# A change to a kernel

A Trainium2 kernel in raw Bass. Each change is traced through the code before it is run; then its result is given, and at the end why.

## The inputs

The reference program's inputs, by name, type and shape:

~~~text
x: float32 [16, 512, 128]
adj: float32 [16, 512, 512]
nodemask: float32 [16, 512]
L0_gnn_weight: float32 [256, 128]
L0_gnn_bias: float32 [128]
L1_gnn_weight: float32 [5, 128, 128]
L1_gnn_w_ih: float32 [384, 128]
L1_gnn_w_hh: float32 [384, 128]
L1_gnn_b_ih: float32 [384]
L1_gnn_b_hh: float32 [384]
~~~

## The kernel

This version passes the check below. Parts that the changes do not touch are left out, as marked.

~~~python
from contextlib import ExitStack
import concourse.bass as bass
from concourse import mybir
ALU = mybir.AluOpType
ACT = mybir.ActivationFunctionType
F32 = mybir.dt.float32
F32R = mybir.dt.float32r
P = 128
LAYERS = 5
LN_EPS = 1e-5
ROW_EPS = 1e-8
UNITS = ((0, 0), (1, 2), (2, 4), (0, 1), (1, 3))
# ... lines 13 to 31 left out
        unit is not None and unit[1] in layers
# ... lines 33 to 36 left out
class Window:
    def __init__(self, batches, first, trip=None):
        self.batches, self.first, self.trip = batches, first, trip
# ... lines 40 to 69 left out
        after = (self, slot + 1) if slot + 1 < SLOTS else (Window(self.batches, self.first + 1, self.trip), 0)
# ... lines 71 to 76 left out
    def prepares(self):
        return -1 <= self.first < self.batches - 1
    def finishes(self):
        return 3 <= self.first < self.batches + 3
    def ramps(self):
        return self.first < 2
# ... lines 83 to 89 stand in the diff
        return self.value(lambda n: count(self.batches, n, slot, layers))
    def carried(self, slot):
        return self.units(slot, range(LAYERS - 1))
    def turned(self, slot):
        return self.units(slot, range(1, LAYERS))
    def until_made(self, slot, layers=range(LAYERS)):
# ... lines 96 to 100 left out
    def prepared(self, each, k):
        return self.value(lambda n: each * (n + 1) + k)
# ... lines 103 to 113 left out
def program(nc, x, xt, adj, adjt, mask, w0, b0, wlt, wiht, whht, gru_b, out):
    B, N, D = x.shape
    C = N // P
    G = 3
    assert D == P and N == 512 and wlt.shape[0] == LAYERS and B >= 6
    with ExitStack() as ctx:
        def sb(name, shape, dtype=F32):
            return ctx.enter_context(nc.sbuf_tensor(name, shape, dtype))
        def bank(name):
            return ctx.enter_context(nc.psum_tensor(name, [P, 512], F32))
        def sem(name):
            return ctx.enter_context(nc.semaphore(name))
        ident = sb("ident", [P, P])
        zeros = sb("zeros", [P, P])
        minus_half = sb("minus_half", [P, C])
        first_sigmoid = sb("first_sigmoid", [P, C])
        mask_cols = sb("mask_cols", [P, B * C])
        bias0 = sb("bias0", [P, D])
        gru_bias = sb("gru_bias", [P, 2 * G])
        bih_cols, bhh_cols = gru_bias[:, 0:G], gru_bias[:, G:2 * G]
        rz_bias = sb("rz_bias", [P, 2])
        w0_in = sb("w0_in", [P, 2 * D])
        w0_hi = sb("w0_hi", [P, 2 * D], F32R)
        w0_lo = sb("w0_lo", [P, 2 * D], F32R)
        wih_t = sb("wih_t", [P, G * D])
        whh_t = sb("whh_t", [P, G * D])
        wl_t = sb("wl_t", [P, LAYERS, D])
        whh_hi = sb("whh_hi", [P, G * D], F32R)
        whh_lo = sb("whh_lo", [P, G * D], F32R)
        wc_hi = sb("wc_hi", [P, LAYERS, G * D], F32R)
# ... lines 144 to 152 stand in the diff
        h_hi = [sb(f"h_hi{i}", [P, N], F32R) for i in range(LAYERS)]
        h_lo = [sb(f"h_lo{i}", [P, N], F32R) for i in range(LAYERS)]
        adjt_hi = sb("adjt_hi", [P, C, N], F32R)
        adjt_lo = sb("adjt_lo", [P, C, N], F32R)
        xt_hi = sb("xt_hi", [P, N], F32R)
        xt_lo = sb("xt_lo", [P, N], F32R)
        y_hi = sb("y_hi", [P, C, D], F32R)
        y_lo = sb("y_lo", [P, C, D], F32R)
        own = sb("own", [P, C, D])
        sum_of = sb("sum_of", [P, C, N])
        mean_t = sb("mean_t", [P, N])
        row_sum = sb("row_sum", [P, C])
        row_eps = sb("row_eps", [P, C])
        row_inv = sb("row_inv", [P, C])
        pre1 = sb("pre1", [P, C, D])
        stats1 = sb("stats1", [P, C, 6])
        mv1 = sb("mv1", [P, C, 2])
        var1 = sb("var1", [P, C])
        rstd1 = sb("rstd1", [P, C])
        x1 = sb("x1", [P, C, D])
        tok_hi = sb("tok_hi", [P, N], F32R)
        tok_lo = sb("tok_lo", [P, N], F32R)
# ... lines 175 to 185 left out
        cent2 = sb("cent2", [P, C, D])
        y_out = sb("y_out", [P, C, D])
        ps_tok = bank("ps_tok")
        ps_hn, ps_r, ps_z, ps_in = bank("ps_hn"), bank("ps_r"), bank("ps_z"), bank("ps_in")
        ps_b = [bank(f"ps_b{i}") for i in range(3)]
# ... lines 191 to 196 stand in the diff
        s_xt_in = sem("s_xt_in")
# ... lines 198 to 204 stand in the diff
        s_xt_hi = sem("s_xt_hi")
        s_xt_lo = sem("s_xt_lo")
        s_adjt_hi = sem("s_adjt_hi")
        s_adjt_lo = sem("s_adjt_lo")
        s_row_sum = sem("s_row_sum")
        s_rinv = sem("s_rinv")
        s_xw = sem("s_xw")
        s_y_hi = sem("s_y_hi")
        s_own = sem("s_own")
        s_nsum = sem("s_nsum")
        s_nsum_out = sem("s_nsum_out")
        s_nsum_tok = sem("s_nsum_tok")
        s_mixed = sem("s_mixed")
        s_pre1 = sem("s_pre1")
        s_stats1 = sem("s_stats1")
        s_mv1 = sem("s_mv1")
        s_var1 = sem("s_var1")
        s_rstd1 = sem("s_rstd1")
        s_x1 = sem("s_x1")
        s_x1_kept = sem("s_x1_kept")
        s_x1_hi = sem("s_x1_hi")
        s_x1_lo = sem("s_x1_lo")
        s_x1t = sem("s_x1t")
        s_h0 = sem("s_h0")
        s_h0_hi = sem("s_h0_hi")
        s_h0_lo = sem("s_h0_lo")
        s_edges = sem("s_edges")
# ... lines 232 to 234 left out
        s_agg = sem("s_agg")
# ... lines 236 to 254 left out
        s_var2 = sem("s_var2")
        s_rstd2 = sem("s_rstd2")
        s_cent2 = sem("s_cent2")
        s_out = sem("s_out")
# ... lines 259 to 271 stand in the diff
            def load_xt(b):
                sp.dma_start(xt_in[:], xt[b]).then_inc(s_xt_in, 16)
            def load_adjt(b):
                sp.dma_start(adjt_in[:], adjt[b].rearrange("(c p) m -> p c m", p=P)).then_inc(s_adjt_in, 16)
            def load_x(b):
                sp.dma_start(x_in[:], x[b].rearrange("(c p) d -> p c d", p=P)).then_inc(s_x_in, 16)
# ... lines 278 to 295 stand in the diff
                    y = x1 if w.first == B + 2 else y_out
                    sp.dma_start(out[w.batch(3)].rearrange("(c p) d -> p c d", p=P), y[:]).then_inc(s_stored, 16)
                if w.loads():
# ... lines 299 to 308 stand in the diff
            for n in range(B - 2, B + 3):
                window(Window(B, n))
            sp.wait_ge(s_stored, 16 * (B + 1))
        @block.gpsimd
        def _(pool):
            pool.sem_inc(s_cent2, 1)
            nc.gpsimd.memset(zeros[:], 0.0).then_inc(s_const, 1)
            nc.gpsimd.memset(minus_half[:], -0.5).then_inc(s_const, 1)
            pool.wait_ge(s_const, 2)
            nc.gpsimd.affine_select(out=ident[:], in_=zeros[:], compare_op=ALU.not_equal, fill=1.0, base=0,
                                    pattern=[[-1, P]], channel_multiplier=1).then_inc(s_const, 1)
# ... lines 320 to 327 stand in the diff
                def rstd1_of_batch():
                    pool.wait_ge(s_var1, w.prepared(1, 1))
                    nc.gpsimd.tensor_tensor(rstd1[:], var1[:], minus_half[:], ALU.pow).then_inc(s_rstd1, 1)
                def last_norm():
                    var, rstd = (var1, rstd1) if w.first == B + 2 else (var2, rstd2)
# ... lines 333 to 345 left out
                for slot in range(SLOTS):
# ... lines 347 to 368 left out
                    if slot == 4 and w.prepares() and not w.ramps():
                        pool.wait_ge(s_h0_hi, w.prepared(1, 1))
                        nc.gpsimd.tensor_tensor(h_lo[0][:], h[0][:], raw(h_hi[0][:]),
                                                ALU.subtract).then_inc(s_h0_lo, 1)
                    if w.unit(slot):
                        pool.wait_ge(s_z, w.units(slot + 1))
# ... lines 375 to 415 stand in the diff
                def h0_of_batch():
                    act.wait_ge(s_x1t, w.prepared(1, 1))
                    evacuate(h[0][:], ps_b[1][:]).then_inc(s_h0, 1)
                def h0_hi_of_batch():
                    act.wait_ge(s_h0, w.prepared(1, 1))
# ... lines 421 to 423 left out
                for slot in range(SLOTS):
                    made = w.unit_before(slot)[1] + 1 if w.unit_before(slot) else None
# ... lines 426 to 431 left out
                    if w.unit(slot):
                        act.wait_ge(s_agg, w.units(slot + 1))
                        evacuate(agg_hi[:], ps_tok[:]).then_inc(s_agg_hi, 1)
                    if w.prepares():
                        if slot == 0 and w.makes_parts():
# ... lines 437 to 458 stand in the diff
                                     x1[:].rearrange("p c d -> p (c d)")).then_inc(s_x1_kept, 1)
                    if w.next_turned(slot):
                        v, s = w.next_turned(slot)
                        act.wait_ge(s_tok, v.turned(s + 1))
                        evacuate(tok_hi[:], ps_tok[:]).then_inc(s_tok_hi, 1)
                    if w.unit_before(slot) and made < LAYERS:
                        act.wait_ge(s_h, w.units(slot))
# ... lines 466 to 488 stand in the diff
                    if w.prepares() and slot == 4:
                        if w.ramps():
                            h0_of_batch()
                        h0_hi_of_batch()
                    if w.unit(slot):
                        act.wait_ge(s_z_sum, w.units(slot + 1))
                        if w.first > 0 or slot > 0:
                            act.wait_ge(s_h, w.units(slot))
                        nc.scalar.activation(z_gate[:], ps_z[:], ACT.Sigmoid, bias=rz_bias[:, 1:2]).then_inc(s_z, 1)
                    if w.prepares():
# ... lines 499 to 571 stand in the diff
                    if w.first < B + 2:
                        dve.wait_ge(s_cent2, w.freed())
                    b = w.batch(3)
                    for c in range(C):
                        last = nc.vector.scalar_tensor_tensor(
# ... lines 577 to 604 left out
                for slot in range(SLOTS):
# ... lines 606 to 609 left out
                    if slot == 0 and 0 <= w.first < 3:
                        dve.wait_ge(s_h0_hi, w.young(1, 1))
                        low_part(h_lo[0][:], h[0][:], h_hi[0][:]).then_inc(s_h0_lo, 1)
                    if w.prepares():
                        if slot == 0 and w.makes_parts():
                            xt_lo_of_batch()
# ... lines 616 to 642 stand in the diff
                    if w.unit_before(slot):
                        dve.wait_ge(s_n, w.units(slot))
                        nc.vector.scalar_tensor_tensor(out=ps_in[:], in0=z_gate[:], scalar=1.0, in1=ps_in[:],
                                                       op0=ALU.subtract, op1=ALU.mult).then_inc(s_zm1n, 1)
                    if w.unit(slot):
                        dve.wait_ge(s_agg_hi, w.units(slot + 1))
                        low_part(agg_lo[:], ps_tok[:], agg_hi[:]).then_inc(s_agg_lo, 1)
# ... lines 650 to 661 stand in the diff
                    if w.unit_before(slot):
# ... lines 663 to 684 stand in the diff
                        moments2()
                        if w.first == B + 2:
                            v = Window(B, B + 1)
                            dve.wait_ge(s_stored, v.freed(16))
# ... lines 689 to 698 left out
                    if w.prepares():
                        if slot == 0 and w.makes_parts():
                            xw_parts(0)
                        if slot == 1:
                            dve.wait_ge(s_rinv, w.prepared(2, 1))
                            nc.vector.reciprocal(row_inv[:], row_eps[:]).then_inc(s_rinv, 1)
                            if not w.ramps():
                                if w.first >= 3:
# ... lines 707 to 721 stand in the diff
            def turn(dst, src):
                return nc.tensor.transpose(dst, src, ident[:])
            def split_product(dst, lhs_hi, lhs_lo, rhs_hi, rhs_lo, start, stop):
# ... lines 725 to 764 stand in the diff
                ring = [pe.snap(w.batch(back) % RING) if w.first - back >= 0 else None for back in range(3)]
                def edges_from(c, back):
                    return edges[:, bass.ds(ring[back], 1), c, :].rearrange("p o m -> p (o m)")
                def state_products(slot):
                    layer = w.unit(slot)[1]
# ... lines 770 to 776 stand in the diff
                    own = w.home(slot)
                    if w.first > 0 or slot > 0:
                        pe.wait_ge(s_rhn, w.units(slot))
                    gate(ps_hn, 2, h_hi[own], h_lo[own], whh_hi, whh_lo, True, True)
# ... lines 781 to 784 left out
                def last_state():
# ... lines 786 to 788 left out
                    for c in range(C):
                        last = turn(ps_b[1][:, c * P:(c + 1) * P], h[LAYERS][:, c * P:(c + 1) * P])
                    last.then_inc(s_last, 1)
                for slot in range(SLOTS):
                    unit = w.unit(slot)
                    layer = w.unit(slot)[1] if w.unit(slot) else None
# ... lines 795 to 801 stand in the diff
                            pe.wait_ge(s_tok_lo, w.turned(slot + 1))
                        for c in range(C):
                            nc.tensor.matmul(ps_tok[:], tok_hi[:, c * P:(c + 1) * P], edges_from(c, unit[0]),
                                             start=c == 0, stop=False)
                        if layer == 0:
                            pe.wait_ge(s_x1_lo, w.young(1, 1))
                        for c in range(C):
# ... lines 809 to 824 stand in the diff
                        state_products(slot)
                    if slot == 1 and w.idles():
                        last_state()
                    if w.prepares() and slot == 4 and not w.ramps():
# ... lines 829 to 831 left out
                    if w.next_turned(slot):
# ... lines 833 to 835 left out
                        for c in range(C):
                            last = turn(ps_tok[:, c * P:(c + 1) * P], h[t][:, c * P:(c + 1) * P])
                        last.then_inc(s_tok, 1)
# ... lines 839 to 852 stand in the diff
                        gate(ps_z, 1, agg_hi, agg_lo, wi_hi, wi_lo, False, True).then_inc(s_z_sum, 1)
                        if w.first > 0 or slot > 0:
                            pe.wait_ge(s_h, w.units(slot))
                        gate(ps_in, 2, agg_hi, agg_lo, wi_hi, wi_lo, True, True).then_inc(s_in_sum, 1)
# ... lines 857 to 868 stand in the diff
    import numpy as _np
    import concourse.bacc as _bacc
    from concourse import mybir as _mybir
    from concourse.bass_utils import run_bass_kernel_spmd as _run
    x, adj, nodemask = _np.asarray(x), _np.asarray(adj), _np.asarray(nodemask)
# ... lines 874 to 896 left out
~~~

## The check

Each version is built for the chip and then run in the instruction-level simulator with its race detector on. The run must end, and the outputs must be finite and agree with the reference within bounds. A version can fail by a data race, a semaphore race, a deadlock, NaN or inf, wrong values, a read of memory that it has not written, or a refusal by the build. The simulator fills memory that was never written with NaN and refuses most reads of bytes that still belong to an earlier tile.

## Change 1, to the kernel above

~~~diff
--- before.py
+++ after.py
@@ -83,7 +83,7 @@
     def leads(self):
         return self.first < 1
     def makes_parts(self):
-        return self.prepares() and self.first != 0
+        return self.prepares() and self.first > 0
     def loads(self):
         return -1 <= self.first < self.batches - 2
     def units(self, slot, layers=range(LAYERS)):
@@ -144,9 +144,12 @@
         wc_lo = sb("wc_lo", [P, LAYERS, G * D], F32R)
         adj_in = sb("adj_in", [P, C, N])
         adjt_in = sb("adjt_in", [P, C, N])
+        second_adj = sb("second_adj", [P, C, N])
+        second_adjt = sb("second_adjt", [P, C, N])
         xt_in = sb("xt_in", [P, N])
         x_in = sb("x_in", [P, C, D])
         RING, KEPT = 4, 4
+        WARM = 16
         edges = sb("edges", [P, RING, C, N], F32R)
         x1_kept = sb("x1_kept", [P, KEPT, C, D])
         h = [sb(f"h{i}", [P, N]) for i in range(LAYERS + 1)]
@@ -191,6 +194,7 @@
         s_small = sem("s_small")
         s_bias0 = sem("s_bias0")
         s_weights = sem("s_weights")
+        s_whh_in = sem("s_whh_in")
         s_adj_in = sem("s_adj_in")
         s_adjt_in = sem("s_adjt_in")
         s_x_in = sem("s_x_in")
@@ -198,7 +202,13 @@
         s_stored = sem("s_stored")
         s_const = sem("s_const")
         s_w0 = sem("s_w0")
+        s_first_adjt = [sem(f"s_first_adjt{j}") for j in range(C)]
+        s_first_adj = [sem(f"s_first_adj{c}") for c in range(C)]
+        s_first_y = sem("s_first_y")
+        s_second_adjt = sem("s_second_adjt")
+        s_second_adj = sem("s_second_adj")
         s_whh = sem("s_whh")
+        s_rz = sem("s_rz")
         s_w_prod = sem("s_w_prod")
         s_wc_hi = sem("s_wc_hi")
         s_wc_lo = sem("s_wc_lo")
@@ -259,13 +269,13 @@
         def raw(ap):
             return ap.bitcast(F32)
         def all_windows(window, eng):
-            for n in range(-1, 3):
+            for n in range(3):
                 window(Window(B, n))
             with eng.Fori(0, B - 4) as trip:
                 window(Window(B, 3, trip))
             for n in range(B - 1, B + 3):
                 window(Window(B, n))
-        product_bank = (ps_hn, ps_in, ps_tok, ps_r, ps_z)
+        product_bank = (ps_tok, ps_in, ps_hn, ps_r, ps_z)
         block = ctx.enter_context(nc.Block())
         @block.sync
         def _(sp):
@@ -278,18 +288,31 @@
             def load_adj(b):
                 sp.dma_start(adj_in[:], adj[b].rearrange("(c p) m -> p c m", p=P)).then_inc(s_adj_in, 16)
             sp.sem_inc(s_stored, 16)
-            load_xt(0)
             sp.dma_start(w0_in[:].rearrange("p (k d) -> p k d", k=2),
                          w0.rearrange("(k p) d -> p k d", p=P)).then_inc(s_w0, 16)
-            load_adjt(0)
-            load_adj(0)
+            load_xt(0)
+            for j in range(C):
+                sp.dma_start(adjt_in[:, j, :], adjt[0][j * P:(j + 1) * P, :]).then_inc(s_first_adjt[j], 16)
+            for c in range(C):
+                sp.dma_start(adj_in[:, c, :], adj[0][c * P:(c + 1) * P, :]).then_inc(s_first_adj[c], 16)
+            sp.sem_inc(s_adjt_in, 2 * 16)
+            sp.sem_inc(s_adj_in, 2 * 16)
+            sp.dma_start(wih_t[:], wiht).then_inc(s_weights, 16)
+            sp.dma_start(wl_t[:], wlt.rearrange("l p d -> p l d")).then_inc(s_weights, 16)
             load_x(0)
+            sp.dma_start(whh_t[:], whht).then_inc(s_whh_in, 16)
+            sp.wait_ge(s_xt_lo, 1)
+            load_xt(1)
+            sp.dma_start(second_adjt[:], adjt[1].rearrange("(c p) m -> p c m", p=P)).then_inc(s_second_adjt, 16)
+            sp.dma_start(second_adj[:], adj[1].rearrange("(c p) m -> p c m", p=P)).then_inc(s_second_adj, 16)
+            sp.wait_ge(s_pre1, 1)
+            load_x(1)
             def window(w):
                 if w.loads():
                     b = w.batch(-2)
                     sp.wait_ge(s_xt_lo, w.prepared(1, 1))
                     load_xt(b)
-                    sp.wait_ge(s_adjt_lo, w.prepared(C, C))
+                    sp.wait_ge(s_adjt_lo, w.prepared(C, C) if w.first > 0 else C)
                     load_adjt(b)
                 if w.finishes():
                     sp.wait_ge(s_out, w.finished(1, 1))
@@ -299,10 +322,10 @@
                     b = w.batch(-2)
                     sp.wait_ge(s_pre1, w.prepared(1, 1))
                     load_x(b)
-                    sp.wait_ge(s_row_sum, w.prepared(C, C))
-                    sp.wait_ge(s_edges, w.prepared(C, C))
+                    sp.wait_ge(s_row_sum, w.prepared(C, C) if w.first > 0 else C)
+                    sp.wait_ge(s_edges, w.prepared(C, C) if w.first > 0 else C)
                     load_adj(b)
-            for n in range(-1, 3):
+            for n in range(3):
                 window(Window(B, n))
             with sp.Fori(0, B - 5) as trip:
                 window(Window(B, 3, trip))
@@ -320,8 +343,19 @@
             pool.dma_start(bias0[:], b0.partition_broadcast(P)).then_inc(s_bias0, 16)
             pool.dma_start(gru_bias[:], gru_b).then_inc(s_small, 16)
             pool.dma_start(mask_cols[:], mask).then_inc(s_small, 16)
+            def first():
+                pool.wait_ge(s_whh, 1)
+                nc.gpsimd.tensor_tensor(whh_lo[:], whh_t[:], raw(whh_hi[:]), ALU.subtract).then_inc(s_whh, 1)
+                pool.wait_ge(s_var1, 1)
+                nc.gpsimd.tensor_tensor(rstd1[:], var1[:], minus_half[:], ALU.pow).then_inc(s_rstd1, 1)
+                pool.wait_ge(s_xt_hi, 2)
+                nc.gpsimd.tensor_tensor(xt_lo[:], xt_in[:], raw(xt_hi[:]), ALU.subtract).then_inc(s_xt_lo, 1)
+                for j in range(C):
+                    pool.wait_ge(s_adjt_hi, C + j + 1)
+                    nc.gpsimd.tensor_tensor(adjt_lo[:, j, :], second_adjt[:, j, :], raw(adjt_hi[:, j, :]),
+                                            ALU.subtract).then_inc(s_adjt_lo, 1)
             def window(w):
-                def adjt_lo_of(j, w=w):
+                def adjt_lo_of(j):
                     pool.wait_ge(s_adjt_hi, w.prepared(C, j + 1))
                     nc.gpsimd.tensor_tensor(adjt_lo[:, j, :], adjt_in[:, j, :], raw(adjt_hi[:, j, :]),
                                             ALU.subtract).then_inc(s_adjt_lo, 1)
@@ -375,41 +409,63 @@
                         nc.gpsimd.tensor_tensor(z_h[:], z_gate[:], h[own][:], ALU.mult).then_inc(s_zh, 1)
                     if slot == w.end_slot() and w.finishes() and not w.prepares() and not w.idles():
                         last_norm()
-                    if slot == 1 and w.first == -1:
-                        adjt_lo_of(0, Window(B, 0))
-                        adjt_lo_of(1, Window(B, 0))
                     if slot == 3 and w.leads():
                         rstd1_of_batch()
-                    if slot == 4 and w.first == -1:
-                        adjt_lo_of(2, Window(B, 0))
-                        adjt_lo_of(3, Window(B, 0))
+            first()
             all_windows(window, pool)
         @block.scalar
         def _(act):
             act.wait_ge(s_const, 2)
             nc.scalar.activation(first_sigmoid[:], minus_half[:], ACT.Sigmoid)
-            act.dma_start(wih_t[:], wiht).then_inc(s_weights, 16)
-            act.dma_start(wl_t[:], wlt.rearrange("l p d -> p l d")).then_inc(s_weights, 16)
-            act.dma_start(whh_t[:], whht).then_inc(s_weights, 16)
             def evacuate(dst, src):
                 return nc.scalar.activation(dst, src, ACT.Copy)
-            def weights():
+            def y_hi_of(half, made):
+                act.wait_ge(s_xw, made)
+                evacuate(y_hi[:, 2 * half:2 * half + 2, 0:D],
+                         ps_b[half][:].rearrange("p (c k d) -> p c k d", c=2, k=2)[:, :, 1, :]).then_inc(s_y_hi, 1)
+            def row_sum_of(c, of):
+                nc.scalar.activation(sum_of[:, c, :], of[:, c, :], ACT.Copy,
+                                     accum_out=row_sum[:, c:c + 1]).then_inc(s_row_sum, 1)
+            def first():
+                act.wait_ge(s_w0, 16)
+                evacuate(w0_hi[:], w0_in[:]).then_inc(s_w0, 1)
+                act.wait_ge(s_xt_in, 16)
+                evacuate(xt_hi[:], xt_in[:]).then_inc(s_xt_hi, 1)
+                for half in range(2):
+                    for j in (2 * half, 2 * half + 1):
+                        act.wait_ge(s_first_adjt[j], 16)
+                        evacuate(adjt_hi[:, j, :], adjt_in[:, j, :]).then_inc(s_adjt_hi, 1)
+                    y_hi_of(half, half + 1)
+                for c in range(C):
+                    if c == C - 1:
+                        act.wait_ge(s_nsum, 1)
+                        evacuate(mean_t[:], ps_b[2][:]).then_inc(s_nsum_out, 1)
+                    act.wait_ge(s_first_adj[c], 16)
+                    row_sum_of(c, adj_in)
+                act.wait_ge(s_whh_in, 16)
+                evacuate(whh_hi[:], whh_t[:]).then_inc(s_whh, 1)
                 for l in range(LAYERS):
                     act.wait_ge(s_w_prod, l + 1)
                     evacuate(wc_hi[:, l, :], product_bank[l][:, 0:G * D]).then_inc(s_wc_hi, 1)
+                act.wait_ge(s_xt_in, 32)
+                evacuate(xt_hi[:], xt_in[:]).then_inc(s_xt_hi, 1)
+                act.wait_ge(s_second_adjt, 16)
+                for j in range(C):
+                    evacuate(adjt_hi[:, j, :], second_adjt[:, j, :]).then_inc(s_adjt_hi, 1)
+                act.wait_ge(s_x1, C)
+                evacuate(tok_hi[:], x1[:].rearrange("p c d -> p (c d)")).then_inc(s_x1_hi, 1)
+                act.wait_ge(s_x1t, 1)
+                evacuate(h[0][:], ps_b[1][:]).then_inc(s_h0, 1)
+                act.wait_ge(s_h0, 1)
+                evacuate(h_hi[0][:], h[0][:]).then_inc(s_h0_hi, 1)
+                evacuate(x1_kept[:, 0, :, :].rearrange("p c d -> p (c d)"),
+                         x1[:].rearrange("p c d -> p (c d)")).then_inc(s_x1_kept, 1)
             def window(w):
                 def adjt_hi_of(j):
                     evacuate(adjt_hi[:, j, :], adjt_in[:, j, :]).then_inc(s_adjt_hi, 1)
-                def xt_hi_of_batch(w=w):
+                def xt_hi_of_batch():
                     act.wait_ge(s_xt_in, w.prepared(16, 16))
                     evacuate(xt_hi[:], xt_in[:]).then_inc(s_xt_hi, 1)
-                def row_sum_of(c):
-                    nc.scalar.activation(sum_of[:, c, :], adj_in[:, c, :], ACT.Copy,
-                                         accum_out=row_sum[:, c:c + 1]).then_inc(s_row_sum, 1)
-                def y_hi_of(half, w=w):
-                    act.wait_ge(s_xw, w.prepared(2, half + 1))
-                    evacuate(y_hi[:, 2 * half:2 * half + 2, 0:D],
-                             ps_b[half][:].rearrange("p (c k d) -> p c k d", c=2, k=2)[:, :, 1, :]).then_inc(s_y_hi, 1)
                 def mean_t_of_batch():
                     act.wait_ge(s_nsum, w.prepared(1, 1))
                     evacuate(mean_t[:], ps_b[2][:]).then_inc(s_nsum_out, 1)
@@ -437,22 +493,21 @@
                             act.wait_ge(s_adjt_in, w.prepared(16, 16))
                             adjt_hi_of(0)
                             adjt_hi_of(1)
-                            if w.first == -1:
-                                adjt_hi_of(2)
-                                adjt_hi_of(3)
                         if slot == 0 and w.first == 0:
-                            act.wait_ge(s_adj_in, w.prepared(16, 16))
-                            row_sum_of(0)
-                            row_sum_of(1)
-                        if slot == 1 and w.first != 0:
+                            y_hi_of(0, w.prepared(2, 1))
+                            y_hi_of(1, w.prepared(2, 2))
+                        if slot == 1 and w.first == 0:
+                            act.wait_ge(s_second_adj, 16)
+                            for c in range(C):
+                                row_sum_of(c, second_adj)
+                        if slot == 1 and w.first > 0:
                             act.wait_ge(s_adj_in, w.prepared(16, 16))
                             for c in range(C):
-                                row_sum_of(c)
+                                row_sum_of(c, adj_in)
                         if slot == 1 and w.leads():
                             mean_t_of_batch()
                         if slot == 4:
-                            if w.first >= 0:
-                                act.wait_ge(s_agg, w.units(slot + 1))
+                            act.wait_ge(s_agg, w.units(slot + 1))
                             act.wait_ge(s_x1, w.prepared(C, C))
                             evacuate(tok_hi[:], x1[:].rearrange("p c d -> p (c d)")).then_inc(s_x1_hi, 1)
                             evacuate(x1_kept[:, bass.ds(kept, 1), :, :].rearrange("p o c d -> p (o c d)"),
@@ -466,23 +521,16 @@
                         new = w.home_made(slot)
                         evacuate(h_hi[new][:], h[new][:]).then_inc(s_h_hi, 1)
                     if w.makes_parts() and slot == 0:
-                        y_hi_of(0)
-                        y_hi_of(1)
-                    if w.first == -1 and slot == 0:
-                        weights()
+                        y_hi_of(0, w.prepared(2, 1))
+                        y_hi_of(1, w.prepared(2, 2))
                     if w.prepares() and slot == 4 and not w.ramps():
                         h0_of_batch()
                     if w.prepares() and slot == 1 and not w.leads():
                         mean_t_of_batch()
-                    if w.first == -1 and slot == 1:
-                        xt_hi_of_batch(Window(B, 0))
-                        act.wait_ge(s_adjt_in, Window(B, 0).prepared(16, 16))
-                        for j in range(C):
-                            adjt_hi_of(j)
-                        y_hi_of(0, Window(B, 0))
-                        y_hi_of(1, Window(B, 0))
                     if w.unit(slot):
                         act.wait_ge(s_r_sum, w.units(slot + 1))
+                        if w.first == 0 and slot == 0:
+                            act.wait_ge(s_rz, 1)
                         if w.first > 0 or slot > 0:
                             act.wait_ge(s_rhn, w.units(slot))
                         nc.scalar.activation(r_gate[:], ps_r[:], ACT.Sigmoid, bias=rz_bias[:, 0:1]).then_inc(s_r, 1)
@@ -499,73 +547,102 @@
                         if slot == 0 and w.first >= 1:
                             adjt_hi_of(2)
                             adjt_hi_of(3)
-                        if slot == 0 and w.first == 0:
-                            row_sum_of(2)
-                            row_sum_of(3)
+            first()
             all_windows(window, act)
         @block.vector
         def _(dve):
             def low_part(dst, src, hi):
                 return nc.vector.tensor_tensor(dst, src, raw(hi), ALU.subtract)
-            dve.wait_ge(s_w0, 16)
-            nc.vector.tensor_copy(w0_hi[:], w0_in[:]).then_inc(s_w0, 1)
-            dve.wait_ge(s_w0, 17)
-            low_part(w0_lo[:], w0_in[:], w0_hi[:]).then_inc(s_w0, 1)
-            def weights():
-                dve.wait_ge(s_small, 2 * 16)
-                nc.vector.tensor_tensor(rz_bias[:], bih_cols[:, 0:2], bhh_cols[:, 0:2], ALU.add).then_inc(s_whh, 1)
-                dve.wait_ge(s_weights, 3 * 16)
-                nc.vector.tensor_copy(whh_hi[:], whh_t[:]).then_inc(s_whh, 1)
-                dve.wait_ge(s_whh, 2)
-                low_part(whh_lo[:], whh_t[:], whh_hi[:]).then_inc(s_whh, 1)
-                for l in range(LAYERS):
+            def product_low(layers):
+                for l in layers:
                     dve.wait_ge(s_wc_hi, l + 1)
                     low_part(wc_lo[:, l, :], product_bank[l][:, 0:G * D], wc_hi[:, l, :]).then_inc(s_wc_lo, 1)
+            def parts(half):
+                return ps_b[half][:].rearrange("p (c k d) -> p c k d", c=2, k=2)
+            def own_of(half):
+                nc.vector.tensor_tensor(own[:, 2 * half:2 * half + 2, :], parts(half)[:, :, 0, :],
+                                        bias0[:].rearrange("p (o d) -> p o d", o=1).to_broadcast([P, 2, D]),
+                                        ALU.add).then_inc(s_own, 1)
+            def row_inverse(made):
+                dve.wait_ge(s_row_sum, C * made)
+                nc.vector.tensor_scalar(row_eps[:], row_sum[:], ROW_EPS, None, ALU.add).then_inc(s_rinv, 1)
+            def first():
+                w = Window(B, -1)
+                dve.wait_ge(s_w0, 17)
+                low_part(w0_lo[:], w0_in[:], w0_hi[:]).then_inc(s_w0, 1)
+                dve.wait_ge(s_xt_hi, 1)
+                low_part(xt_lo[:], xt_in[:], xt_hi[:]).then_inc(s_xt_lo, 1)
+                for half in range(2):
+                    for j in (2 * half, 2 * half + 1):
+                        dve.wait_ge(s_adjt_hi, j + 1)
+                        low_part(adjt_lo[:, j, :], adjt_in[:, j, :], adjt_hi[:, j, :]).then_inc(s_adjt_lo, 1)
+                    dve.wait_ge(s_y_hi, half + 1)
+                    low_part(y_lo[:, 2 * half:2 * half + 2, 0:D], parts(half)[:, :, 1, :],
+                             y_hi[:, 2 * half:2 * half + 2, 0:D]).then_inc(s_first_y, 1)
+                dve.wait_ge(s_bias0, 16)
+                own_of(0)
+                own_of(1)
+                for c in range(C):
+                    dve.wait_ge(s_first_adj[c], 16)
+                    nc.vector.tensor_scalar(edges[:, 0, c, :], adj_in[:, c, :], 0.0, None,
+                                            ALU.not_equal).then_inc(s_edges, 1)
+                row_inverse(1)
+                dve.wait_ge(s_rinv, 1)
+                nc.vector.reciprocal(row_inv[:], row_eps[:]).then_inc(s_rinv, 1)
+                mean_parts(w)
+                residual(w)
+                stats1_of(range(C))
+                dve.wait_ge(s_stats1, C)
+                moments1(w)
+                product_low((0, 1))
+                norm1(w)
+                product_low((2,))
+                dve.wait_ge(s_x1_hi, 1)
+                low_part(tok_lo[:], x1[:].rearrange("p c d -> p (c d)"), tok_hi[:]).then_inc(s_x1_lo, 1)
+                product_low((3, 4))
+                dve.wait_ge(s_small, 2 * 16)
+                nc.vector.tensor_tensor(rz_bias[:], bih_cols[:, 0:2], bhh_cols[:, 0:2], ALU.add).then_inc(s_rz, 1)
+            def mean_parts(w):
+                dve.wait_ge(s_nsum_tok, w.prepared(1, 1))
+                dve.wait_ge(s_rinv, w.prepared(2, 2))
+                for c in range(C):
+                    last = nc.vector.scalar_tensor_tensor(
+                        out=ps_b[0][:, c * D:(c + 1) * D], in0=ps_b[0][:, c * D:(c + 1) * D],
+                        scalar=row_inv[:, c:c + 1], in1=own[:, c, :], op0=ALU.mult, op1=ALU.add)
+                last.then_inc(s_mixed, 1)
+            def residual(w):
+                dve.wait_ge(s_x_in, w.prepared(16, 16))
+                dve.wait_ge(s_mixed, w.prepared(1, 1))
+                nc.vector.scalar_tensor_tensor(out=pre1[:], in0=ps_b[0][:].rearrange("p (c d) -> p c d", c=C),
+                                               scalar=0.0, in1=x_in[:],
+                                               op0=ALU.max, op1=ALU.add).then_inc(s_pre1, 1)
+                dve.wait_ge(s_pre1, w.prepared(1, 1))
+            def stats1_of(cs):
+                for c in cs:
+                    nc.vector.bn_stats(stats1[:, c, :], pre1[:, c, :]).then_inc(s_stats1, 1)
+            def moments1(w):
+                for c in range(C):
+                    nc.vector.bn_aggr(mv1[:, c, :], stats1[:, c, :]).then_inc(s_mv1, 1)
+                dve.wait_ge(s_mv1, w.prepared(C, C))
+                nc.vector.tensor_scalar(var1[:], mv1[:, :, 1], LN_EPS, None, ALU.add).then_inc(s_var1, 1)
+            def norm1(w):
+                dve.wait_ge(s_rstd1, w.prepared(1, 1))
+                for c in range(C):
+                    nc.vector.tensor_scalar(x1[:, c, :], pre1[:, c, :], mv1[:, c, 0:1],
+                                            rstd1[:, c:c + 1], ALU.subtract, ALU.mult).then_inc(s_x1, 1)
             def window(w):
-                def xt_lo_of_batch(w=w):
+                def xt_lo_of_batch():
                     dve.wait_ge(s_xt_hi, w.prepared(1, 1))
                     low_part(xt_lo[:], xt_in[:], xt_hi[:]).then_inc(s_xt_lo, 1)
-                def xw_parts(half, w=w):
-                    ps = ps_b[half][:].rearrange("p (c k d) -> p c k d", c=2, k=2)
-                    if w.first < 0:
-                        dve.wait_ge(s_bias0, 16)
+                def xw_parts(half):
                     dve.wait_ge(s_y_hi, w.prepared(2, half + 1))
-                    low_part(y_lo[:, 2 * half:2 * half + 2, 0:D], ps[:, :, 1, :], y_hi[:, 2 * half:2 * half + 2, 0:D])
-                    nc.vector.tensor_tensor(own[:, 2 * half:2 * half + 2, :], ps[:, :, 0, :],
-                                            bias0[:].rearrange("p (o d) -> p o d", o=1).to_broadcast([P, 2, D]),
-                                            ALU.add).then_inc(s_own, 1)
-                def mean_parts():
-                    dve.wait_ge(s_nsum_tok, w.prepared(1, 1))
-                    dve.wait_ge(s_rinv, w.prepared(2, 2))
-                    for c in range(C):
-                        last = nc.vector.scalar_tensor_tensor(
-                            out=ps_b[0][:, c * D:(c + 1) * D], in0=ps_b[0][:, c * D:(c + 1) * D],
-                            scalar=row_inv[:, c:c + 1], in1=own[:, c, :], op0=ALU.mult, op1=ALU.add)
-                    last.then_inc(s_mixed, 1)
-                def norm1():
-                    dve.wait_ge(s_rstd1, w.prepared(1, 1))
-                    for c in range(C):
-                        nc.vector.tensor_scalar(x1[:, c, :], pre1[:, c, :], mv1[:, c, 0:1],
-                                                rstd1[:, c:c + 1], ALU.subtract, ALU.mult).then_inc(s_x1, 1)
-                def residual():
-                    dve.wait_ge(s_x_in, w.prepared(16, 16))
-                    dve.wait_ge(s_mixed, w.prepared(1, 1))
-                    nc.vector.scalar_tensor_tensor(out=pre1[:], in0=ps_b[0][:].rearrange("p (c d) -> p c d", c=C),
-                                                   scalar=0.0, in1=x_in[:],
-                                                   op0=ALU.max, op1=ALU.add).then_inc(s_pre1, 1)
-                    dve.wait_ge(s_pre1, w.prepared(1, 1))
-                def moments1():
-                    for c in range(C):
-                        nc.vector.bn_aggr(mv1[:, c, :], stats1[:, c, :]).then_inc(s_mv1, 1)
-                    dve.wait_ge(s_mv1, w.prepared(C, C))
-                    nc.vector.tensor_scalar(var1[:], mv1[:, :, 1], LN_EPS, None, ALU.add).then_inc(s_var1, 1)
-                def stats1_of(cs):
-                    for c in cs:
-                        nc.vector.bn_stats(stats1[:, c, :], pre1[:, c, :]).then_inc(s_stats1, 1)
+                    low_part(y_lo[:, 2 * half:2 * half + 2, 0:D], parts(half)[:, :, 1, :],
+                             y_hi[:, 2 * half:2 * half + 2, 0:D])
+                    own_of(half)
                 def edges_of(cs):
                     for c in cs:
                         nc.vector.tensor_scalar(edges[:, bass.ds(ring, 1), c, :].rearrange("p o m -> p (o m)"),
-                                                adj_in[:, c, :], 0.0, None, ALU.not_equal).then_inc(s_edges, 1)
+                                                (adj_in if w.first > 0 else second_adj)[:, c, :], 0.0, None, ALU.not_equal).then_inc(s_edges, 1)
                 def pre2_of_batch():
                     dve.wait_ge(s_last, w.finished(1, 1))
                     dve.wait_ge(s_x1_kept, w.finished(1, 1))
@@ -616,27 +693,22 @@
                         if slot == 1 and w.makes_parts():
                             xw_parts(1)
                         if slot == 2 and w.leads():
-                            mean_parts()
-                            if w.first == -1:
-                                xt_lo_of_batch(Window(B, 0))
+                            mean_parts(w)
                         if slot == 2 and not w.ramps():
                             edges_of((2,))
                         if slot == 4 and w.leads():
-                            residual()
+                            residual(w)
                             stats1_of(range(C))
                             dve.wait_ge(s_stats1, w.prepared(C, C))
-                            moments1()
-                            if w.first == -1:
-                                xw_parts(0, Window(B, 0))
-                                xw_parts(1, Window(B, 0))
+                            moments1(w)
                         if slot == 3 and not w.ramps():
-                            residual()
+                            residual(w)
                             stats1_of((0, 1))
                         if slot == 4 and w.first == 1:
                             dve.wait_ge(s_stats1, w.prepared(C, C))
-                            moments1()
+                            moments1(w)
                         if slot == 4 and not w.ramps():
-                            norm1()
+                            norm1(w)
                     if slot == 2 and w.idles():
                         dve.wait_ge(s_end_read, w.finished(1, 1))
                         stats2_of((0, 1, 2))
@@ -650,12 +722,10 @@
                     if slot == 1 and w.idles():
                         pre2_of_batch()
                     if slot == 4 and w.ramps():
-                        norm1()
-                        if w.first == -1:
-                            edges_of(range(2, C))
+                        norm1(w)
                     if slot == 0 and w.first == 0:
-                        dve.wait_ge(s_adj_in, w.prepared(16, 16))
-                        edges_of(range(C))
+                        xw_parts(0)
+                        xw_parts(1)
                     if w.prepares() and slot == 3 and not w.ramps():
                         stats1_of((2, 3))
                         dve.wait_ge(s_stats1, w.prepared(C, C))
@@ -663,22 +733,19 @@
                         dve.wait_ge(s_zh, w.units(slot))
                         dve.wait_ge(s_zm1n, w.units(slot))
                         nc.vector.tensor_tensor(h[w.home_made(slot)][:], z_h[:], ps_in[:], ALU.subtract).then_inc(s_h, 1)
-                    if w.first == -1 and slot == 1:
-                        weights()
                     if w.prepares():
                         if slot == 2 and not w.leads():
-                            mean_parts()
+                            mean_parts(w)
                             if not w.ramps():
                                 edges_of((3,))
                         if slot == 3 and not w.ramps():
-                            moments1()
+                            moments1(w)
                     if slot == 1 and w.finishes() and not w.idles():
                         pre2_of_batch()
                         if slot == w.end_slot():
                             stats2_of_batch()
                     if w.prepares() and slot == 1:
-                        dve.wait_ge(s_row_sum, w.prepared(C, C))
-                        nc.vector.tensor_scalar(row_eps[:], row_sum[:], ROW_EPS, None, ALU.add).then_inc(s_rinv, 1)
+                        row_inverse(w.prepared(1, 1))
                     if w.finishes() and slot == w.end_slot() and not w.idles():
                         if slot > 1:
                             stats2_of_batch()
@@ -707,15 +774,16 @@
                                     dve.wait_ge(s_agg, w.last_layers())
                                 edges_of((0, 1))
                     if slot == 2 and w.first == 1:
-                        residual()
+                        residual(w)
                     if w.unit(slot):
                         dve.wait_ge(s_r, w.units(slot + 1))
                         nc.vector.scalar_tensor_tensor(out=r_hn[:], in0=ps_hn[:], scalar=bhh_cols[:, 2:3],
                                                        in1=r_gate[:], op0=ALU.add, op1=ALU.mult).then_inc(s_rhn, 1)
                     if slot == 2 and w.first == 1:
                         stats1_of(range(C))
-                    if slot == 1 and w.ramps() and w.first != 0:
-                        edges_of(range(2) if w.first == -1 else range(C))
+                    if slot == 1 and w.first == 1 or slot == 3 and w.first == 0:
+                        edges_of(range(C))
+            first()
             all_windows(window, dve)
         @block.tensor
         def _(pe):
@@ -725,40 +793,54 @@
                 nc.tensor.matmul(dst, lhs_hi, rhs_hi, start=start, stop=False)
                 nc.tensor.matmul(dst, lhs_hi, rhs_lo, start=False, stop=False)
                 return nc.tensor.matmul(dst, lhs_lo, rhs_hi, start=False, stop=stop)
-            def weights():
-                pe.wait_ge(s_weights, 3 * 16)
+            def sums_by_tokens(made):
+                pe.wait_ge(s_nsum_out, made)
+                for c in range(C):
+                    last = turn(ps_b[0][:, c * P:(c + 1) * P], mean_t[:, c * P:(c + 1) * P])
+                last.then_inc(s_nsum_tok, 1)
+            def own_products(half):
+                for c in range(2):
+                    ts = slice((2 * half + c) * P, (2 * half + c + 1) * P)
+                    last = split_product(ps_b[half][:, c * 2 * D:(c + 1) * 2 * D], xt_hi[:, ts], xt_lo[:, ts],
+                                         w0_hi[:], w0_lo[:], True, True)
+                last.then_inc(s_xw, 1)
+            def neighbour_sums(js, made):
+                for j in js:
+                    pe.wait_ge(s_adjt_lo, made + j + 1)
+                    last = split_product(ps_b[2][:], y_hi[:, j, :], y_lo[:, j, :], adjt_hi[:, j, :],
+                                         adjt_lo[:, j, :], j == 0, j == C - 1)
+                return last
+            def x1_turn():
+                for c in range(C):
+                    last = turn(ps_b[1][:, c * P:(c + 1) * P], x1[:, c, :])
+                last.then_inc(s_x1t, 1)
+            def first():
+                pe.wait_ge(s_const, 3)
+                for _ in range(WARM):
+                    turn(ps_z[:, 0:P], zeros[:])
+                pe.wait_ge(s_w0, 18)
+                pe.wait_ge(s_xt_lo, 1)
+                own_products(0)
+                own_products(1)
+                pe.wait_ge(s_first_y, 1)
+                neighbour_sums((0, 1), 0)
+                pe.wait_ge(s_first_y, 2)
+                neighbour_sums((2, 3), 0).then_inc(s_nsum, 1)
+                pe.wait_ge(s_own, 1)
+                sums_by_tokens(1)
+                pe.wait_ge(s_weights, 2 * 16)
                 for l in range(LAYERS):
                     nc.tensor.matmul(product_bank[l][:, 0:G * D], wl_t[:, l, :], wih_t[:],
                                      start=True, stop=True).then_inc(s_w_prod, 1)
-            pe.wait_ge(s_const, 3)
-            pe.wait_ge(s_w0, 18)
+                pe.wait_ge(s_own, 2)
+                pe.wait_ge(s_x1, C)
+                x1_turn()
             def window(w):
-                def sums_by_tokens():
-                    pe.wait_ge(s_nsum_out, w.prepared(1, 1))
-                    for c in range(C):
-                        last = turn(ps_b[0][:, c * P:(c + 1) * P], mean_t[:, c * P:(c + 1) * P])
-                    last.then_inc(s_nsum_tok, 1)
                 def first_state():
                     pe.wait_ge(s_x1, w.prepared(C, C))
                     if w.finishes():
                         pe.wait_ge(s_end_read, w.finished(1, 1))
-                    if w.first == -1:
-                        pe.wait_ge(s_own, 4)
-                    for c in range(C):
-                        last = turn(ps_b[1][:, c * P:(c + 1) * P], x1[:, c, :])
-                    last.then_inc(s_x1t, 1)
-                def own_products(half):
-                    for c in range(2):
-                        ts = slice((2 * half + c) * P, (2 * half + c + 1) * P)
-                        last = split_product(ps_b[half][:, c * 2 * D:(c + 1) * 2 * D], xt_hi[:, ts], xt_lo[:, ts],
-                                             w0_hi[:], w0_lo[:], True, True)
-                    last.then_inc(s_xw, 1)
-                def neighbour_sums(js):
-                    for j in js:
-                        pe.wait_ge(s_adjt_lo, w.prepared(C, j + 1))
-                        last = split_product(ps_b[2][:], y_hi[:, j, :], y_lo[:, j, :], adjt_hi[:, j, :],
-                                             adjt_lo[:, j, :], j == 0, j == C - 1)
-                    return last
+                    x1_turn()
                 def gate(dst, g, hi, lo, weights_hi, weights_lo, start, stop):
                     gs = slice(g * D, (g + 1) * D)
                     return split_product(dst[:], weights_hi[:, gs], weights_lo[:, gs], hi[:], lo[:], start, stop)
@@ -770,7 +852,7 @@
                     if layer == 0:
                         if w.first == 0:
                             pe.wait_ge(s_wc_lo, LAYERS)
-                            pe.wait_ge(s_whh, 3)
+                            pe.wait_ge(s_whh, 2)
                         pe.wait_ge(s_h0_lo, w.young(1, 1))
                     else:
                         pe.wait_ge(s_h_lo, w.until_made(slot, range(LAYERS - 1)))
@@ -795,7 +877,7 @@
                     if unit:
                         if layer == 0:
                             if w.first == 0:
-                                pe.wait_ge(s_wc_lo, LAYERS)
+                                pe.wait_ge(s_wc_lo, 1)
                             pe.wait_ge(s_edges, w.young(C, C))
                             pe.wait_ge(s_x1_hi, w.young(1, 1))
                         else:
@@ -809,16 +891,19 @@
                             last = nc.tensor.matmul(ps_tok[:], tok_lo[:, c * P:(c + 1) * P],
                                                     edges_from(c, unit[0]), start=False, stop=c == C - 1)
                         last.then_inc(s_agg, 1)
-                    if w.first == -1 and slot == 1:
-                        weights()
+                    if w.first == 0 and slot == 0:
+                        pe.wait_ge(s_xt_lo, 2)
+                        pe.wait_ge(s_pre1, 1)
+                        pe.wait_ge(s_h0, 1)
+                        own_products(0)
+                        own_products(1)
                     if w.prepares():
                         if slot == 1:
                             pe.wait_ge(s_own, w.prepared(2, 1))
-                            if w.first >= 0:
-                                pe.wait_ge(s_nsum_out, w.prepared(1, 0))
-                            neighbour_sums((0, 1))
+                            pe.wait_ge(s_nsum_out, w.prepared(1, 0))
+                            neighbour_sums((0, 1), w.prepared(C, 0))
                         if slot == 2 and not w.leads():
-                            sums_by_tokens()
+                            sums_by_tokens(w.prepared(1, 1))
                     if slot == 1 and w.finishes() and not w.idles():
                         last_state()
                     if unit:
@@ -839,14 +924,13 @@
                     if w.prepares():
                         if slot == 0 and w.makes_parts():
                             pe.wait_ge(s_xt_lo, w.prepared(1, 1))
-                            if w.first >= 0:
-                                pe.wait_ge(s_pre1, w.prepared(1, 0))
-                                pe.wait_ge(s_h0, w.prepared(1, 0))
+                            pe.wait_ge(s_pre1, w.prepared(1, 0))
+                            pe.wait_ge(s_h0, w.prepared(1, 0))
                             own_products(0)
                             own_products(1)
                         if slot == 1:
                             pe.wait_ge(s_own, w.prepared(2, 2))
-                            neighbour_sums((2, 3)).then_inc(s_nsum, 1)
+                            neighbour_sums((2, 3), w.prepared(C, 0)).then_inc(s_nsum, 1)
                     if unit:
                         wi_hi, wi_lo = wc_hi[:, layer, :], wc_lo[:, layer, :]
                         gate(ps_r, 0, agg_hi, agg_lo, wi_hi, wi_lo, False, True).then_inc(s_r_sum, 1)
@@ -857,12 +941,8 @@
                     if slot == 4 and w.ramps():
                         first_state()
                     if slot == 1 and w.leads():
-                        sums_by_tokens()
-                        if w.first == -1:
-                            pe.wait_ge(s_xt_lo, 2)
-                            pe.wait_ge(s_pre1, 1)
-                            own_products(0)
-                            own_products(1)
+                        sums_by_tokens(w.prepared(1, 1))
+            first()
             all_windows(window, pe)
 def kernel(x, adj, nodemask, L0_gnn_weight, L0_gnn_bias, L1_gnn_weight, L1_gnn_w_ih, L1_gnn_w_hh, L1_gnn_b_ih,
            L1_gnn_b_hh):
~~~

### Trace

1. The hunks, in order.
- `makes_parts` becomes `first > 0`.
- New SBUF: `second_adj`, `second_adjt` (8 KiB per partition each). New constant `WARM = 16`.
- New semaphores: `s_whh_in`, `s_first_adjt[4]`, `s_first_adj[4]`, `s_first_y`, `s_second_adjt`, `s_second_adj`, `s_rz`.
- `all_windows` starts at 0 in place of -1; `product_bank` swaps `ps_tok` and `ps_hn`.
- Sync: batch 0 comes in per-chunk loads, batch 1 into the `second_*` buffers, the weights move here, and some window 0 waits drop to `C`.
- Pool gains `first()` with `whh_lo`, `rstd1`, `xt_lo`, `adjt_lo`.
- Scalar gains `first()`. `w0_hi` and `whh_hi` move to it, and window -1 code goes.
- Vector gains `first()`, with helpers hoisted and window 0 order changed.
- Tensor gains `first()` with warm transposes. Window 0 gets `own_products` at slot 0, and the `s_wc_lo` wait falls to 1.

2. Space. The printed tiles come to about 168 KiB before the change, and the left-out lines 175 to 185 hold the rest. Eleven tiles of 2 KiB each would make 190, plus 16 gives 206 against about 208. A likelier content is eight such tiles plus small statistics, near 200. The exact sum cannot be formed; it does not show an overflow.

3. Input counts. After the first batch, `sp.sem_inc(s_adjt_in, 2 * 16)` gives 32. Window 0 loads batch 2, giving 48. Window 1 waits `prepared(16, 16)` = 16*2+16 = 48. `s_adj_in` is the same. `s_xt_in`: batches 0 and 1 give 32 and window 0 gives 48, which window 1 needs. `s_x_in`: 16, 32, then 48. Every batch is loaded exactly once; window -1 formerly loaded batch 1.

4. Are the input buffers overwritten too soon? `load_xt(1)` follows `s_xt_lo` ≥ 1, and that subtraction waited for `s_xt_hi`, so both reads are done. Window 0 overwrites `adjt_in` after `s_adjt_lo` ≥ 4, and the four Vector increments come after each Scalar read. `adj_in` waits for `s_row_sum` ≥ 4 and `s_edges` ≥ 4, which are batch 0's only readers. `load_x(1)` waits for `s_pre1` ≥ 1. The `second_*` buffers are written once.

5. Can two engines' increments of one semaphore mix? `s_adjt_lo` gets 4 from Vector and then 4 from Pool. Pool waits for `s_adjt_hi` ≥ 5, which Scalar reaches only after `s_w_prod`. Tensor issues that product after `neighbour_sums`, whose last wait was `s_adjt_lo` ≥ 4. Matmuls complete in program order, so the old `adjt_hi` and `adjt_lo` are also read by then. `s_xt_lo` is 1 from Vector and 2 from Pool, by the same chain. `s_whh` is Scalar then Pool, chained by a wait. `s_w0` is 16, 17, 18. The two DMAs on `s_weights` are awaited only at the full 32.

6. Banks in `first()`. `own_products` gives `s_xw` 1 and 2. `y_hi_of(0, 1)` reads `ps_b[0]` while Tensor may write `ps_b[1]`: different banks. Vector reads `ps_b[half]` after `s_y_hi`, so Scalar is out of it. Does `sums_by_tokens(1)` write `ps_b[0]` too early? It has waited for `s_own` ≥ 1 and `s_first_y`, and `own_of(0)` is the last reader. `own_of(1)` may still run, on `ps_b[1]`.

7. That leaves `own[:, 2:4]`: `mean_parts` reads it, and Tensor waited only for the first `s_own`. Vector waits for `s_rinv` ≥ 2 first, raised by a reciprocal issued after `own_of(1)` on the strictly FIFO Vector queue, with a further increment and wait at `s_rinv` ≥ 1. No open read-after-write remains, because that wait stands between the two.

8. Product banks. The warm transposes write `ps_z[:, 0:P]` from `zeros` and `ident` after `s_const` ≥ 3; product 4 then starts `ps_z` afresh. Scalar reads bank l after `s_w_prod`, Vector after `s_wc_hi`. Is the weaker `s_wc_lo` ≥ 1 sufficient before the first aggregation? It writes `ps_tok`, and `product_bank[0]` is now `ps_tok`, so its only readers are finished. The others (`ps_hn`, `ps_r`, `ps_z`, `ps_in`) come after the `pe.wait_ge(s_wc_lo, LAYERS)` that `state_products` keeps.

9. Deadlock in `first()`. Scalar reaches the weight products after `s_nsum` and `s_whh_in`, whose DMA is issued before Sync's first wait. Vector's `product_low((0, 1))` needs only those. Pool's `rstd1` stands behind `s_whh` ≥ 1, raised by Scalar before the products. Then come `norm1`, `s_x1` = 4 and Scalar's `tok_hi`; Vector then waits for `s_x1_hi`. Tensor's `x1_turn` needs `s_own` 2 and `s_x1` 4. Before `s_x1`, Scalar waits for `s_xt_in` 32 and `s_second_adjt`, both issued after `s_xt_lo` ≥ 1. No cycle.

10. Window 0, slot 0. Tensor aggregates, then waits `s_xt_lo` 2, `s_pre1` 1 and `s_h0` 1: `ps_b[0]` was last read by `residual`, `ps_b[1]` by the `h[0]` copy. Scalar does `agg_hi`, then `y_hi_of` at `s_xw` 3 and 4. Vector does `agg_lo`, then `xw_parts` at `s_y_hi` 3 and 4. Then `state_products` needs `s_whh` 2 and `s_h0_lo` 1, and Scalar waits for `s_rz`. All sources are earlier in their queues. `bhh_cols` is covered by Vector's `s_small` wait in `first()`.

11. Window 0, slots 1 to 4. `neighbour_sums((0, 1), 4)` waits `s_adjt_lo` 5 and 6, and `s_own` 3. Row sums of batch 1 reach 8, and `row_inverse(2)` waits for 8; `s_rinv` goes to 3, then 4, and `mean_parts` needs 4. `row_sum` of batch 0 was read before `s_x1`, which Scalar awaited.

12. `edges_of(range(C))` at slot 3 reads `second_adj` without a wait on its DMA. Is it ordered? At slot 1 Vector waits `s_row_sum` ≥ 8, raised by Scalar after `act.wait_ge(s_second_adj, 16)`. The edge is transitive and holds. In window 1, slot 1, `row_inverse` awaits 12 before the edges, which covers `adj_in`. Window 1's Tensor needs `s_edges` 8, and slot 3 supplies it.

13. Window 1 reuse. Scalar rewrites `xt_hi` after its own `s_xw` ≥ 4 wait in window 0, and `adjt_hi` after `s_nsum` ≥ 2. The `x1` overwrite in window 0, slot 4 comes after Vector has waited for `s_y_hi` 3, issued on Scalar after the `x1_kept` copy. The slot `x1_kept[:, 0]` and `edges[:, 0]` are batch 0's index modulo 4.

14. Operands. Pool touches only SBUF in its new subtractions. Each new Vector operation has at most one PSUM input. The F32R outputs are written by rounding copies, subtractions or `ALU.not_equal` operations of the kind already used. The left-out Pool lines 347 to 368 may hold batch work guarded by `makes_parts`; they are not judged.

15. Weighing: no count or order disagrees in the printed lines. The riskiest new access is the slot 3 read of `second_adj` by Vector, closed by `dve.wait_ge(s_row_sum, C * made)`; next comes the first write of `ps_tok`, closed by `s_wc_lo` ≥ 1. SBUF space and the left-out lines remain as small doubts. The forecast is a pass.

Verdict before the run: it passes the check (chance of passing: 85 in 100).

### Result

The version passed the check.

## Why change 1 passed

A near version failed with a semaphore race:

~~~text
SemaphoreRace: SP (I-78) increments semaphore 105:s_adjt_in from 32 to 48 and is not ordered after Activation (I-428)'s wait for it >= 32, which can be met by SP (I-71) (incremented it to 32) and also by this update: on hardware the wait may pass after either.
~~~

From that version to this one:

~~~diff
--- before.py
+++ after.py
@@ -206,4 +206,6 @@
         s_first_adj = [sem(f"s_first_adj{c}") for c in range(C)]
         s_first_y = sem("s_first_y")
+        s_second_adjt = sem("s_second_adjt")
+        s_second_adj = sem("s_second_adj")
         s_whh = sem("s_whh")
         s_rz = sem("s_rz")
@@ -294,6 +296,6 @@
             for c in range(C):
                 sp.dma_start(adj_in[:, c, :], adj[0][c * P:(c + 1) * P, :]).then_inc(s_first_adj[c], 16)
-            sp.sem_inc(s_adjt_in, 16)
-            sp.sem_inc(s_adj_in, 16)
+            sp.sem_inc(s_adjt_in, 2 * 16)
+            sp.sem_inc(s_adj_in, 2 * 16)
             sp.dma_start(wih_t[:], wiht).then_inc(s_weights, 16)
             sp.dma_start(wl_t[:], wlt.rearrange("l p d -> p l d")).then_inc(s_weights, 16)
@@ -302,6 +304,6 @@
             sp.wait_ge(s_xt_lo, 1)
             load_xt(1)
-            sp.dma_start(second_adjt[:], adjt[1].rearrange("(c p) m -> p c m", p=P)).then_inc(s_adjt_in, 16)
-            sp.dma_start(second_adj[:], adj[1].rearrange("(c p) m -> p c m", p=P)).then_inc(s_adj_in, 16)
+            sp.dma_start(second_adjt[:], adjt[1].rearrange("(c p) m -> p c m", p=P)).then_inc(s_second_adjt, 16)
+            sp.dma_start(second_adj[:], adj[1].rearrange("(c p) m -> p c m", p=P)).then_inc(s_second_adj, 16)
             sp.wait_ge(s_pre1, 1)
             load_x(1)
@@ -448,5 +450,5 @@
                 act.wait_ge(s_xt_in, 32)
                 evacuate(xt_hi[:], xt_in[:]).then_inc(s_xt_hi, 1)
-                act.wait_ge(s_adjt_in, 32)
+                act.wait_ge(s_second_adjt, 16)
                 for j in range(C):
                     evacuate(adjt_hi[:, j, :], second_adjt[:, j, :]).then_inc(s_adjt_hi, 1)
@@ -496,4 +498,5 @@
                             y_hi_of(1, w.prepared(2, 2))
                         if slot == 1 and w.first == 0:
+                            act.wait_ge(s_second_adj, 16)
                             for c in range(C):
                                 row_sum_of(c, second_adj)
@@ -545,6 +548,4 @@
                             adjt_hi_of(2)
                             adjt_hi_of(3)
-                        if slot == 0 and w.first == 0:
-                            act.wait_ge(s_adj_in, w.prepared(16, 16))
             first()
             all_windows(window, act)
~~~

The near version broke at the completion count of the second `adjt` load. In the near version that load brought `s_adjt_in` from 16 to 32, and Scalar's `act.wait_ge(s_adjt_in, 32)` waited for it. Sync's next load on that semaphore then brought it to 48. The message names these as I-71, I-428 and I-78; by the count, I-78 is window 0's `load_adjt(b)`.

In window 0, two waits stand before that load. `s_xt_lo` at 2 proves only that Scalar finished `xt_hi`, the instruction just before its wait. The other, `w.prepared(C, C) if w.first > 0 else C`, asks `s_adjt_lo` for 4, which batch 0 alone supplies. Neither follows Scalar's wait or the second load's completion, nor does Sync's earlier wait for `s_pre1` 1, so both loads could be in flight on one counter. The rule is the message's: an increment that could also meet a wait must be ordered after it, or after the increments that the wait counted. The DMA page gives the chip's reason: early engine completions of a later DMA can fill an earlier count. On a chip this was not run.

Now `sp.sem_inc(s_adjt_in, 2 * 16)` sets 32 at once, and the second load has `s_second_adjt`, incremented once and awaited at 16. The first printed wait on `s_adjt_in` is window 1's 48. The next load waits for `s_adjt_lo` 12, which Pool reaches only after Scalar's `adjt_hi` copies that follow that 48.

The trace in hindsight. The forecast was right. Steps 3 and 9 came nearest to the decisive point: the count of 48, and `s_second_adjt` as the wait Scalar makes. Neither asked whether the next load's increment is ordered after an earlier wait on the same semaphore, or after the increments which that wait counted. Step 5 asked about increments by two engines, and about two Sync loads on one semaphore only for `s_weights`, while the near fault had both increments on Sync.

Step 12's ordering of `second_adj` holds. Step 2's eight further tiles was a guess at left-out lines; the build settles the space. Step 14's unseen lines, and `young` in step 12, are covered by the simulator run only.

To carry over. When a prologue loads two batches ahead on one DMA semaphore, check that each later load's increment is ordered after the consumer's wait for the earlier one, or after the earlier load's own increment, besides checking the totals; a separate semaphore for the extra buffer removes the question.
